# A change to a kernel

A Trainium2 kernel in raw Bass. Each change is traced through the code before it is run; then its result is given, and at the end why.

## The inputs

The reference program's inputs, by name, type and shape:

~~~text
L0_attn_x: float32 [32, 512, 256]
L0_attn_Wq: float32 [256, 256]
L0_attn_bq: float32 [256]
L0_attn_Wk: float32 [256, 256]
L0_attn_bk: float32 [256]
L0_attn_Wv: float32 [256, 256]
L0_attn_bv: float32 [256]
L0_attn_Wp: float32 [256, 256]
L0_attn_bp: float32 [256]
L0_attn_Wo: float32 [256, 256]
L0_attn_bo: float32 [256]
L0_attn_u: float32 [1, 16, 1, 16]
L0_attn_v: float32 [1, 16, 1, 16]
L0_ffn_gate_w: float32 [256, 8]
L0_ffn_w1: float32 [8, 256, 1024]
L0_ffn_w2: float32 [8, 1024, 256]
~~~

## The kernel

This version passes the check below. Parts that the changes do not touch are left out, as marked.

~~~python
from contextlib import ExitStack
import numpy as np
import concourse.bass as bass
from concourse import mybir
ALU = mybir.AluOpType
ACT = mybir.ActivationFunctionType
F32 = mybir.dt.float32
F32R = mybir.dt.float32r
BF16 = mybir.dt.bfloat16
AX_X = mybir.AxisListType.X
P = 128
D = 256
DC = D // P
B = 32
S = 512
TT = S // P
H = 16
HD = D // H
NQ = 4
QH = H // NQ
PH = 2
NP = H // PH
PR = PH * HD
COPIES = P // PR
NE = 8
F = 1024
FC = F // P
CAP = 2 * S // NE
HALF = B // 2
GB = 4
NG = B // GB
# ... lines 32 to 34 left out
def wait(eng, sem, value):
    if isinstance(value, int) and value <= 0:
        return
    eng.wait_ge(sem, value)
def wait_alone(eng, sem, value):
    wait(eng, sem, value)
    if not isinstance(value, int):
        eng.nop(nofuse=True)
# ... lines 43 to 54 left out
    def sb(self, name, shape, dt=F32):
        return self.ctx.enter_context(self.nc.sbuf_tensor(f"{self.phase}_{name}", shape, dt))
    def ps(self, name, shape):
        return self.ctx.enter_context(self.nc.psum_tensor(f"{self.phase}_{name}", shape, F32))
    def sem(self, name):
        return self.ctx.enter_context(self.nc.semaphore(f"{self.phase}_{name}"))
def shape_constants():
# ... lines 62 to 66 left out
    ident = np.eye(P, dtype=np.float32)
    slots = np.tile(np.arange(CAP, dtype=np.float32), (P, 1))
    slot_col = np.arange(P, dtype=np.float32).reshape(P, 1)
    keep = np.zeros((P, PH), np.float32)
    for hh in range(PH):
        for copy in range(COPIES):
            row = copy * PH * HD + HD * hh
            keep[row:row + HD, hh] = 1.0
    return sinusoid, ident, slots, slot_col, keep
def norm_phase(nc, x, gate_w, ident_d, xn_d, xt_d, gate):
    with ExitStack() as ctx:
        m = Memory(nc, ctx, "norm")
        ident = m.sb("ident", [P, P])
# ... lines 80 to 90 left out
        gp = m.ps("gp", [P, 2, S])
# ... lines 92 to 104 left out
        stored = [m.sem(f"stored{s}") for s in range(2)]
        with nc.Block() as block:
            @block.sync
            def _(sp):
                sp.dma_start(ident[:, :], ident_d).then_inc(const_in, 16)
                sp.dma_start(gw[:, :, :], gate_w.rearrange("(c p) e -> p c e", p=P)).then_inc(const_in, 16)
                def body(i):
                    for s in range(2):
# ... lines 113 to 116 left out
                        sp.dma_start(xt_d[bass.ds(b, 1)].rearrange("o p k c t -> p (o k) c t"), xts[:, s].bitcast(F32)).then_inc(stored[s], 16)
                first_apart(sp, B // 2, body)
                for s in range(2):
                    sp.wait_ge(stored[s], 32 * (B // 2))
            @block.gpsimd
            def _(pool):
                def body(i):
                    for s in range(2):
                        b = i * 2 + s
                        wait_alone(pool, normed, b - 1)
                        pool.dma_start(xin[:, s], x[bass.ds(b, 1)].rearrange("o (t p) d -> p (o t) d", p=P)).then_inc(x_in[s], 16)
                first_apart(pool, B // 2, body)
            @block.vector
            def _(dve):
# ... lines 131 to 134 left out
                dve.tensor_tensor(gws[:, 1], gw[:, :, :], gws[:, 0].bitcast(F32), ALU.subtract).then_inc(split, 1)
                def low_part(b, s):
                    dve.wait_ge(high, b + 1)
                    dve.tensor_tensor(xts[:, s, 1], tp[:, s], xts[:, s, 0].bitcast(F32), ALU.subtract).then_inc(low, 1)
                def body(i):
                    for s in range(2):
# ... lines 141 to 152 left out
                        wait(dve, stored[s], i * 32)
                        wait(dve, turned, b - 1)
                        for t in range(TT):
                            ins = dve.tensor_scalar(xn[:, s, t], xin[:, s, t], mv[:, s, t, 0:1], rstd[:, s, t:t + 1],
                                                    ALU.subtract, ALU.mult)
                        ins.then_inc(normed, 1)
# ... lines 159 to 161 left out
            def _(act):
                act.wait_ge(split, 1)
                def keep_scores(b, s):
                    act.wait_ge(scored, b + 1)
                    act.activation(gate[:, bass.ds(b, 1)], gp[:, s:s + 1, 0:TT * NE].rearrange("p o (t e) -> p o t e", e=NE),
                                   ACT.Copy).then_inc(kept, 1)
                def body(i):
                    for s in range(2):
# ... lines 170 to 173 left out
                        wait(act, stored[s], i * 32)
                        act.activation(xts[:, s, 0], tp[:, s], ACT.Copy).then_inc(high, 1)
# ... lines 176 to 181 left out
            def _(pe):
                pe.wait_ge(const_in, 32)
                pe.wait_ge(split, 3)
                def scores(b, s):
                    pe.wait_ge(low, b + 1)
                    wait(pe, kept, b - 1)
                    for t in range(TT):
                        for k, (w, a) in enumerate(SPLITS):
                            for c in range(DC):
                                ins = pe.matmul(gp[:, s, t * NE:(t + 1) * NE], xts[:, s, a, c, t * P:(t + 1) * P],
                                                gws[:, w, c, :], start=(k == 0 and c == 0), stop=(k == 2 and c == DC - 1))
                    ins.then_inc(scored, 1)
                def body(i):
                    for s in range(2):
# ... lines 196 to 198 left out
                        for c in range(DC):
                            for t in range(TT):
                                ins = pe.transpose(tp[:, s, c, t * P:(t + 1) * P], xn[:, s, t, c * P:(c + 1) * P], ident[:, :])
                        ins.then_inc(turned, 1)
                        if not (isinstance(i, int) and b == 0):
# ... lines 204 to 210 stand in the diff
        ident = m.sb("ident", [P, P])
        top = m.sb("top", [P, B * TT])
        den = m.sb("den", [P, B * TT])
        inv = m.sb("inv", [P, B * TT])
        probs = m.sb("probs", [P, B, TT, NE])
        by_tile = m.sb("by_tile", [P, TT, B, NE])
        rows = m.sb("rows", [P, 2, S])
# ... lines 218 to 221 left out
        order = m.sb("order", [P, 2, S])
        slot = m.sb("slot", [P, 2, S])
        slot_b = m.sb("slot_b", [P, 2, S], BF16)
        tp = m.ps("tp", [P, 2, S])
        tb = m.ps("tb", [P, 2, S])
# ... lines 227 to 233 stand in the diff
        slotted = m.sem("slotted")
        back = m.sem("back")
        stored = m.sem("stored")
        g3 = gate[:, :, :, :].rearrange("p b t e -> p (b t) e")
        p3 = probs[:, :, :, :].rearrange("p b t e -> p (b t) e")
        with nc.Block() as block:
# ... lines 240 to 248 stand in the diff
                dve.tensor_reduce(top[:, :], g3, AX_X, ALU.max).then_inc(step, 1)
                dve.wait_ge(step, 1)
                spread = top[:, :].unsqueeze(2).to_broadcast([P, B * TT, NE])
                dve.tensor_tensor(p3, g3, spread, ALU.subtract).then_inc(step, 1)
                dve.wait_ge(exped, 1)
                dve.tensor_reduce(den[:, :], p3, AX_X, ALU.add).then_inc(step, 1)
                dve.wait_ge(step, 3)
                dve.reciprocal(inv[:, :], den[:, :]).then_inc(step, 1)
                dve.wait_ge(step, 4)
                dve.tensor_tensor(by_tile[:, :, :, :].rearrange("p t b e -> p b t e"), probs[:, :, :, :],
                                  inv[:, :].rearrange("p (b t) -> p b t", t=TT).unsqueeze(3).to_broadcast([P, B, TT, NE]),
                                  ALU.mult).then_inc(step, 1)
                dve.wait_ge(turned, 1)
                for h in range(2):
                    dve.tensor_copy(rows[:, h], tp[:, h]).then_inc(row, 1)
                dve.wait_ge(row, 2)
                for k in range(CAP // 8):
                    for h in range(2):
                        src = rows if k == 0 else work
                        if k:
                            dve.wait_ge(taken[h], 2 * k)
                        dve.max(best[:, h], src[:, h]).then_inc(taken[h], 1)
                    for h in range(2):
                        src = rows if k == 0 else work
                        dve.wait_ge(taken[h], 2 * k + 1)
                        dve.match_replace(work[:, h], best[:, h], src[:, h], -1.0).then_inc(taken[h], 1)
                for h in range(2):
                    dve.wait_ge(taken[h], 2 * (CAP // 8))
                    dve.tensor_scalar(mask[:, h], work[:, h], 0.0, None, ALU.is_lt).then_inc(taken[h], 1)
                    dve.wait_ge(taken[h], 2 * (CAP // 8) + 1)
                    dve.tensor_tensor_scan(order[:, h], ones[:, :], mask[:, h], 0.0, ALU.mult, ALU.add).then_inc(taken[h], 1)
                    dve.wait_ge(taken[h], 2 * (CAP // 8) + 2)
                    dve.tensor_tensor(order[:, h], order[:, h], mask[:, h], ALU.mult).then_inc(taken[h], 1)
# ... lines 282 to 290 stand in the diff
                                    tb[:, h].rearrange("p (t b e) -> p t b e", t=TT, e=NE))
            @block.scalar
# ... lines 293 to 300 stand in the diff
                pe.wait_ge(step, 5)
                for h in range(2):
                    for t in range(TT):
                        ins = pe.transpose(tp[:, h, t * P:(t + 1) * P],
                                           by_tile[:, t, h * HALF:(h + 1) * HALF, :].rearrange("p b e -> p (b e)"), ident[:, :])
                ins.then_inc(turned, 1)
                pe.wait_ge(slotted, 2)
                for h in range(2):
# ... lines 309 to 315 stand in the diff
        xn = m.sb("xn", [P, 2, TT, D])
# ... lines 317 to 327 stand in the diff
        low = m.sem("low")
        picked = m.sem("picked")
        gathered = m.sem("gathered")
        out_a = m.sem("out_a")
        out_b = m.sem("out_b")
        stored = [m.sem(f"stored{s}") for s in range(2)]
        def compare(eng, t, s, b):
            return eng.tensor_tensor(pick[:, s, t],
                                     slots[:, :].unsqueeze(1).to_broadcast([P, NE, CAP]),
                                     slot_t[:, bass.ds(b, 1), t, :].rearrange("p o e -> p (o e)").unsqueeze(2).to_broadcast([P, NE, CAP]),
                                     ALU.is_equal)
        with nc.Block() as block:
            @block.sync
            def _(sp):
                sp.dma_start(slots[:, :], slots_d).then_inc(const_in, 16)
                def body(i):
                    for s in range(2):
                        b = i * 2 + s
                        wait_alone(sp, out_a, (b + 1) * 2)
                        wait_alone(sp, out_b, (b + 1) * 2)
# ... lines 348 to 356 stand in the diff
            def _(pool):
                def body(i):
                    for s in range(2):
                        b = i * 2 + s
                        wait_alone(pool, low, b - 1)
                        pool.dma_start(xn[:, s], xn_d[bass.ds(b, 1)].rearrange("o p t d -> p (o t) d")).then_inc(x_in[s], 16)
                first_apart(pool, B // 2, body)
            @block.vector
            def _(dve):
                dve.wait_ge(const_in, 16)
                def evacuate(b, s, turn):
                    wait(dve, stored[s], turn * 32)
                    for k in (0, 2):
                        dve.wait_ge(gathered, b * 4 + k + 1)
                        dve.tensor_copy(out[:, s, k // 2, 0:4], gp[:, s, k].rearrange("p (e k) -> p e k", e=4)).then_inc(out_a, 1)
                def body(i):
                    for s in range(2):
                        b = i * 2 + s
                        wait(dve, gathered, (b - 1) * 4)
                        for t in range(TT):
                            compare(dve, t, s, b).then_inc(picked, 1)
                        dve.wait_ge(high, b + 1)
# ... lines 379 to 387 stand in the diff
            def _(act):
                def evacuate(b, s, turn):
                    wait(act, stored[s], turn * 32)
                    for k in (1, 3):
                        act.wait_ge(gathered, b * 4 + k + 1)
                        act.activation(out[:, s, k // 2, 4:8], gp[:, s, k].rearrange("p (e k) -> p e k", e=4),
                                       ACT.Copy).then_inc(out_b, 1)
                def body(i):
                    for s in range(2):
# ... lines 397 to 399 left out
                        act.activation(xs[:, s, 0], xn[:, s], ACT.Copy).then_inc(high, 1)
# ... lines 401 to 405 left out
            def _(pe):
                def body(i):
                    for s in range(2):
                        b = i * 2 + s
                        pe.wait_ge(picked, (b + 1) * TT)
# ... lines 411 to 426 stand in the diff
                                                    pick[:, s, t, q * 4:(q + 1) * 4, :],
                                                    start=(t == 0 and a == 0), stop=(t == TT - 1 and a == 1))
                            ins.then_inc(gathered, 1)
                first_apart(pe, B // 2, body)
def attention_phase(nc, w, consts, xt_d, xs_d, att_d, sums_d):
    sin_d, ident_d, keep_d = consts
# ... lines 433 to 437 left out
    with ExitStack() as ctx:
        m = Memory(nc, ctx, "att")
        ident = m.sb("ident", [P, P])
# ... lines 441 to 446 left out
        bv = m.sb("bv", [P, D])
        wq = m.sb("wq", [P, 2, DC, NP, P], F32R)
        wk = m.sb("wk", [P, 2, DC, NP, P], F32R)
        wv = m.sb("wv", [P, 2, DC, D], F32R)
# ... lines 451 to 461 left out
        vst = m.sb("vst", [P, TT, D])
# ... lines 463 to 469 left out
        sp_ = m.ps("sp", [P, 2, S])
# ... lines 471 to 521 left out
        with nc.Block() as block:
            @block.sync
            def _(sp):
# ... lines 525 to 529 left out
                for copy in range(COPIES):
                    rows = slice(PR * copy, PR * (copy + 1))
# ... lines 532 to 547 left out
                def store_o(b, q):
                    wait_alone(sp, o_out, b * NQ + q + 1)
                    at = bass.ds(b + q // NQ, 1)
                    dst = att_d[at].rearrange("o (q h v) t -> (o q) v h t", q=NQ, h=QH)
                    for t in range(TT):
                        sp.dma_start(dst[q % NQ, :, :, t * P:(t + 1) * P], osb[32 * t:32 * t + HD, q % 2]).then_inc(o_stored[q % 2], 16)
                    for t in range(TT):
                        row = 32 * t + HD
# ... lines 556 to 565 left out
                def body(b):
                    first = isinstance(b, int) and b == 0
# ... lines 568 to 616 left out
            def _(act):
# ... lines 618 to 653 left out
                def values(b):
                    act.wait_ge(v_staged, b * 2 + 2)
                    wait(act, o_full, b * H)
                    for c in range(2):
                        ins = act.activation(val[:, 2 * c:2 * c + 2, :, 0:HD],
# ... lines 659 to 674 left out
                def body(b):
                    first = isinstance(b, int) and b == 0
# ... lines 677 to 706 left out
            def _(dve):
# ... lines 708 to 740 left out
                def add(b, k, t):
# ... lines 742 to 746 left out
                    dve.tensor_tensor_reduce(out=shared[:, k % 4, t], in0=sp_[:, t % 2], in1=shifted[:, k % NX, t], scale=1.0,
                                             scalar=NEG, op0=ALU.add, op1=ALU.max,
                                             accum_out=mx[:, k % 4, t:t + 1]).then_inc(added, 1)
# ... lines 750 to 760 left out
                def body(b):
                    first = isinstance(b, int) and b == 0
# ... lines 763 to 785 left out
            def _(pe):
                pe.wait_ge(const_in, 16 * CONST_LOADS)
                pe.wait_ge(set_hi, 3 * DC + 1)
                for q in range(NP):
                    wait(pe, p_lo, 2 * q)
                    for c in range(DC):
                        ins = pe.matmul(mp[:, :], wpd[:, c, q, :], sinus[:, c, :], start=(c == 0), stop=(c == DC - 1))
# ... lines 793 to 795 left out
                def project(weight, p, sem):
                    for k, (wi, xi) in enumerate(SPLITS):
                        for c in range(DC):
                            ins = pe.matmul(mp[:, :], weight[:, wi, c, p % NP, :], xt[:, xi, c, :],
# ... lines 800 to 811 left out
                def project_v(b, half, after, low):
                    pe.wait_ge(low, after)
                    wait(pe, v_staged, b * 2 + half)
                    for t in range(2):
                        tok = (2 * half + t) * P
                        for k, (wi, xi) in enumerate(SPLITS):
                            for c in range(DC):
                                ins = pe.matmul(mp[:, t * D:(t + 1) * D], xt[:, xi, c, tok:tok + P], wv[:, wi, c, :],
                                                start=(k == 0 and c == 0), stop=(k == 2 and c == DC - 1))
                    ins.then_inc(v_full, 1)
                def position(b, k, half):
# ... lines 823 to 826 left out
                    for t in range(2):
                        tok = (2 * half + t) * P
                        ins = pe.matmul(xp[:, t, :], qv[:, k % 4, tok:tok + P], pos[:, k // PH % NP, :], start=True, stop=True)
                    ins.then_inc(x_full, 1)
# ... lines 831 to 838 left out
                def turn(b, k, c):
# ... lines 840 to 845 left out
                    for t in range(TT):
                        ins = pe.transpose(tp[:, c % 2, t * P:(t + 1) * P], shared[:, k % 4, t, c * P:(c + 1) * P], ident[:, :])
                    ins.then_inc(t_full, 1)
                def times_values(b, k):
# ... lines 850 to 853 left out
                    for c in range(TT):
# ... lines 855 to 858 left out
                        for t in range(TT):
                            ins = pe.matmul(op[32 * t:32 * t + 32, k % QH * P:(k % QH + 1) * P], val[:, c, k % H, :],
                                            pt[:, k % 2, c, t * P:(t + 1) * P], start=(c == 0), stop=(c == TT - 1))
                    ins.then_inc(o_full, 1)
# ... lines 863 to 870 left out
                def body(b):
                    first = isinstance(b, int) and b == 0
                    last = isinstance(b, int) and b == B - 1
                    for k in range(H):
                        queries, keys = queries_at(k, last), keys_at(k, last)
                        half = values_at(k, last)
                        for t in range(TT):
                            if t:
                                content(b, k, t)
                            if not (first and k < LAG):
# ... lines 881 to 891 left out
                        if not (first and k < LAG):
                            times_values(b, k - LAG)
                content(0, 0, 0)
                ends_apart(pe, B, body)
                for k in range(LAG):
                    for t in range(TT):
                        turn(B, k - LAG, t)
# ... lines 899 to 905 stand in the diff
        w2s = m.sb("w2s", [P, FC, D])
        w1p = m.sb("w1p", [P, 2, DC, F], F32R)
        w2p = m.sb("w2p", [P, 2, FC, D], F32R)
        xf = m.sb("xf", [P, 2, DC, GB, CAP])
        xp = m.sb("xp", [P, 2, 2, DC, GB * CAP], F32R)
        hf = m.sb("hf", [P, 2, S])
        hp = m.sb("hp", [P, 2, 2, FC, S], F32R)
# ... lines 913 to 921 stand in the diff
        w1_in = m.sem("w1_in")
        w2_in = m.sem("w2_in")
        w1_high = m.sem("w1_high")
        w1_low = m.sem("w1_low")
# ... lines 926 to 935 left out
        y_out = m.sem("y_out")
        y_stored = [m.sem(f"y_stored{s}") for s in range(2)]
        with nc.Block() as block:
            @block.sync
            def _(sp):
                def load_w(e):
                    wait_alone(sp, w1_low, e)
                    sp.dma_start(w1s[:, :, :], w1[bass.ds(e, 1)].rearrange("o (c p) f -> p (o c) f", p=P)).then_inc(w1_in, 16)
                    wait_alone(sp, w2_low, e)
                    sp.dma_start(w2s[:, :, :], w2[bass.ds(e, 1)].rearrange("o (c p) d -> p (o c) d", p=P)).then_inc(w2_in, 16)
                def load_x(e, g):
                    t = e * NG + g
                    wait_alone(sp, x_low, t - 1)
# ... lines 949 to 965 stand in the diff
                sp.wait_ge(inv_stored, 16)
            @block.gpsimd
            def _(pool):
                def body(e):
                    for g in range(NG):
                        t = e * NG + g
                        wait_alone(pool, y_out, (t + 1) * GB)
                        pool.dma_start(y_d[g * GB:(g + 1) * GB, :, bass.ds(e, 1), :].rearrange("b p o d -> p (b o) d"),
                                       ys[:, g % 2]).then_inc(y_stored[g % 2], 16)
                ends_apart(pool, NE, body)
                for s in range(2):
                    wait_alone(pool, y_stored[s], NE * NG // 2 * 16)
            @block.scalar
            def _(act):
                def split_w(stage, parts, arrived, done, used, e, when):
                    act.wait_ge(arrived, (e + 1) * 16)
                    wait(act, used, when)
                    act.activation(parts[:, 0], stage[:, :, :], ACT.Copy).then_inc(done, 1)
                def split_x(e, g):
                    t = e * NG + g
                    act.wait_ge(x_in[g % 2], (e * (NG // 2) + g // 2 + 1) * 32)
                    wait(act, up_full, (t - 1) * FC)
                    act.activation(xp[:, g % 2, 0], xf[:, g % 2].rearrange("p c b k -> p c (b k)"), ACT.Copy).then_inc(x_high, 1)
                def body(e):
                    last = isinstance(e, int) and e == NE - 1
                    split_w(w1s, w1p, w1_in, w1_high, up_full, e, e * (NG * FC))
                    for g in range(NG):
                        t = e * NG + g
                        for f in range(FC):
                            act.wait_ge(up_full, t * FC + f + 1)
                            if f == 0:
                                wait(act, y_full, (t - 1) * GB)
# ... lines 998 to 1000 left out
                            if f == 2 and not (last and g == NG - 1):
                                split_x(e, g + 1)
                        if g == 0:
                            split_w(w2s, w2p, w2_in, w2_high, y_full, e, e * (NG * GB))
# ... lines 1005 to 1007 left out
            def _(dve):
                def split_x(e, g):
                    t = e * NG + g
                    dve.wait_ge(x_high, t + 1)
                    dve.tensor_tensor(xp[:, g % 2, 1], xf[:, g % 2].rearrange("p c b k -> p c (b k)"),
                                      xp[:, g % 2, 0].bitcast(F32), ALU.subtract).then_inc(x_low, 1)
                def y_evacuate(e, g, k):
                    t = e * NG + g
# ... lines 1016 to 1024 stand in the diff
                    dve.wait_ge(w1_high, e + 1)
                    dve.tensor_tensor(w1p[:, 1], w1s[:, :, :], w1p[:, 0].bitcast(F32), ALU.subtract).then_inc(w1_low, 1)
                    for g in range(NG):
                        t = e * NG + g
                        for f in range(FC):
                            dve.wait_ge(h_full, t * FC + f + 1)
                            dve.tensor_tensor(hp[:, g % 2, 1, f], hf[:, f % 2], hp[:, g % 2, 0, f].bitcast(F32),
                                              ALU.subtract).then_inc(h_low, 1)
                            if f == 2 and not (last and g == NG - 1):
# ... lines 1034 to 1047 stand in the diff
                    y_evacuate(NE, -1, k)
            @block.tensor
            def _(pe):
                def down(e, g, k, half):
                    t = e * NG + g
                    if half == 0:
# ... lines 1054 to 1056 left out
                        wait(pe, y_out, t * GB + k - 1)
                    for f in range(4 * half, 4 * half + 4):
                        for s, (hi, wi) in enumerate(SPLITS):
                            ins = pe.matmul(yp[:, k % 2, 0:D], hp[:, g % 2, hi, f, k * CAP:(k + 1) * CAP], w2p[:, wi, f, :],
                                            start=(f == 0 and s == 0), stop=(f == FC - 1 and s == 2))
                    if half == 1:
                        ins.then_inc(y_full, 1)
                def body(e):
                    first = isinstance(e, int) and e == 0
                    pe.wait_ge(w1_low, e + 1)
                    for g in range(NG):
                        t = e * NG + g
                        pe.wait_ge(x_low, t + 1)
                        for f in range(FC):
                            wait(pe, h_full, t * FC + f - 3)
                            for s, (wi, xi) in enumerate(SPLITS):
                                for c in range(DC):
                                    ins = pe.matmul(up[:, f % 4, :], w1p[:, wi, c, f * P:(f + 1) * P], xp[:, g % 2, xi, c, :],
                                                    start=(s == 0 and c == 0), stop=(s == 2 and c == DC - 1))
                            ins.then_inc(up_full, 1)
                            if not (first and g == 0):
                                down(e, g - 1, f // 2, f % 2)
                ends_apart(pe, NE, body)
                for k in range(GB):
                    down(NE, -1, k, 0)
                    down(NE, -1, k, 1)
def combine_phase(nc, x, Wo, bo, slot_col_d, slot_d, y_d, att_d, inv_d, out):
    with ExitStack() as ctx:
        m = Memory(nc, ctx, "out")
        wo = m.sb("wo", [P, DC, D])
        bob = m.sb("bob", [P, D])
        slot_col = m.sb("slot_col", [P, 1])
        srow = m.sb("srow", [P, 2, NE, S], BF16)
        hot = m.sb("hot", [P, 2, NE, S], F32R)
        y = m.sb("y", [P, 2, NE, D])
        yh = m.sb("yh", [P, 2, 2, NE, D], F32R)
        att = m.sb("att", [P, 2, DC, S])
        inv = m.sb("inv", [P, 2, DC, S])
        xi = m.sb("xi", [P, 2, TT, D])
        xb = m.sb("xb", [P, 2, TT, D])
        ffn = m.sb("ffn", [P, 2, TT, D], BF16)
        res = m.sb("res", [P, 2, TT, D])
        ap = m.ps("ap", [P, 2, 2, 2, D])
        fp = m.ps("fp", [P, 4, 2, D])
        const_in = m.sem("const_in")
        rows_in = [m.sem(f"rows_in{s}") for s in range(2)]
        y_in = [m.sem(f"y_in{s}") for s in range(2)]
        b_in = [m.sem(f"b_in{s}") for s in range(2)]
        placed = m.sem("placed")
# ... lines 1106 to 1114 left out
        stored = [m.sem(f"stored{s}") for s in range(2)]
        with nc.Block() as block:
            @block.sync
            def _(sp):
                sp.dma_start(slot_col[:, :], slot_col_d).then_inc(const_in, 16)
                sp.dma_start(wo[:, :, :], Wo.rearrange("(c p) n -> p c n", p=P)).then_inc(const_in, 16)
                sp.dma_start(bob[:, :], bo.partition_broadcast(P)).then_inc(const_in, 16)
                def body(i):
                    for s in range(2):
                        b = i * 2 + s
                        wait_alone(sp, y_low, b - 1)
                        sp.dma_start(y[:, s], y_d[bass.ds(b, 1)].rearrange("o p e d -> p (o e) d")).then_inc(y_in[s], 16)
                        wait_alone(sp, a_full, (b - 1) * 2)
                        sp.dma_start(att[:, s], att_d[bass.ds(b, 1)].rearrange("o (c p) t -> p (o c) t", p=P)).then_inc(b_in[s], 16)
                        for c in range(DC):
                            heads = inv_d[bass.ds(b, 1), c * (H // DC):(c + 1) * (H // DC)]
                            sp.dma_start(inv[:, s, c], heads.rearrange("o h t -> (o h) t").unsqueeze(1).to_broadcast([H // DC, HD, S])
                                         ).then_inc(b_in[s], 16)
                        wait_alone(sp, biased, b - 1)
                        sp.dma_start(xi[:, s], x[bass.ds(b, 1)].rearrange("o (t p) d -> p (o t) d", p=P)).then_inc(b_in[s], 16)
                first_apart(sp, B // 2, body)
            @block.gpsimd
            def _(pool):
                def load_rows(b, s):
                    wait_alone(pool, placed, (b - 1) * NE)
                    pool.dma_start(srow[:, s], slot_d[bass.ds(b * NE, NE)].rearrange("e t -> (e t)").partition_broadcast(P)
                                   .rearrange("p (e t) -> p e t", e=NE)).then_inc(rows_in[s], 16)
                load_rows(0, 0)
                pool.wait_ge(const_in, 48)
                def body(i):
                    last = isinstance(i, int) and i == B // 2 - 1
                    for s in range(2):
# ... lines 1147 to 1150 left out
                        pool.tensor_tensor(att[:, s], att[:, s], inv[:, s], ALU.mult).then_inc(divided, 1)
                        wait_alone(pool, a_out, (b - 1) * 2)
                        pool.tensor_tensor(xb[:, s], xi[:, s], bob[:, :].unsqueeze(1).to_broadcast([P, TT, D]), ALU.add).then_inc(biased, 1)
                ends_apart(pool, B // 2, body)
            @block.vector
            def _(dve):
                dve.wait_ge(const_in, 48)
                def finish(b, s, turn):
                    dve.wait_ge(biased, b + 1)
                    wait(dve, stored[s], turn * 16)
                    for k in range(2):
                        dve.wait_ge(a_full, b * 2 + k + 1)
                        dve.tensor_tensor(res[:, s, 2 * k:2 * k + 2], ap[:, s, k], xb[:, s, 2 * k:2 * k + 2], ALU.add).then_inc(a_out, 1)
                    dve.wait_ge(a_out, b * 2 + 2)
                    for k in range(2):
                        dve.wait_ge(f_out, b * 2 + k + 1)
                        dve.tensor_tensor(res[:, s, 2 * k:2 * k + 2], res[:, s, 2 * k:2 * k + 2],
                                          ffn[:, s, 2 * k:2 * k + 2], ALU.add).then_inc(summed, 1)
                def body(i):
                    for s in range(2):
                        b = i * 2 + s
                        dve.wait_ge(rows_in[s], (i + 1) * 16)
                        wait(dve, f_full, (b - 1) * 2)
                        for e in range(NE):
                            dve.tensor_scalar(hot[:, s, e], srow[:, s, e], slot_col[:, 0:1], None, ALU.is_equal).then_inc(placed, 1)
                        dve.wait_ge(y_high, b + 1)
                        dve.tensor_tensor(yh[:, s, 1], y[:, s], yh[:, s, 0].bitcast(F32), ALU.subtract).then_inc(y_low, 1)
# ... lines 1178 to 1182 left out
            def _(act):
                def evacuate(b, s):
                    wait(act, summed, (b - 1) * 2)
                    for k in range(2):
                        act.wait_ge(f_full, b * 2 + k + 1)
                        act.activation(ffn[:, s, 2 * k:2 * k + 2], fp[:, 2 * s + k], ACT.Copy).then_inc(f_out, 1)
                def store(b, s):
                    act.wait_ge(summed, (b + 1) * 2)
                    act.dma_start(out[bass.ds(b, 1)].rearrange("o (t p) d -> p (o t) d", p=P), res[:, s]).then_inc(stored[s], 16)
                def body(i):
                    first = isinstance(i, int)
                    for s in range(2):
# ... lines 1195 to 1197 left out
                        act.activation(yh[:, s, 0], y[:, s], ACT.Copy).then_inc(y_high, 1)
                        if not (first and b == 0):
                            evacuate(b - 1, 1 - s)
                        if not first:
# ... lines 1202 to 1206 left out
                for s in range(2):
                    act.wait_ge(stored[s], B // 2 * 16)
            @block.tensor
            def _(pe):
                pe.wait_ge(const_in, 48)
                def body(i):
                    for s in range(2):
# ... lines 1214 to 1217 left out
                        for k in range(2):
                            for t in range(2):
                                tok = (2 * k + t) * P
                                for c in range(DC):
                                    ins = pe.matmul(ap[:, s, k, t], att[:, s, c, tok:tok + P], wo[:, c], start=(c == 0), stop=(c == DC - 1))
                            ins.then_inc(a_full, 1)
                        wait(pe, f_out, (b - 1) * 2)
                        pe.wait_ge(placed, (b + 1) * NE)
                        pe.wait_ge(y_low, b + 1)
                        for k in range(2):
                            for t in range(2):
                                tok = (2 * k + t) * P
                                for e in range(NE):
                                    for part in range(2):
                                        ins = pe.matmul(fp[:, 2 * s + k, t], hot[:, s, e, tok:tok + P], yh[:, s, part, e],
                                                        start=(e == 0 and part == 0), stop=(e == NE - 1 and part == 1))
                            ins.then_inc(f_full, 1)
                first_apart(pe, B // 2, body)
def build(nc, x, Wq, bq, Wk, bk, Wv, bv, Wp, bp, Wo, bo, u, v, gate_w, w1, w2, out):
    names = ("sinusoid", "ident", "slots", "slot_col", "keep")
    c = {n: nc.inline_tensor(a, name=f"const_{n}").ap() for n, a in zip(names, shape_constants())}
# ... lines 1239 to 1260 stand in the diff
_OUTS = [((B, S, D), "float32")]
def kernel(**inputs):
    import numpy as _np
    import concourse.bacc as _bacc
    from concourse import mybir as _mybir
# ... lines 1266 to 1268 left out
    for name in _INS:
        a = _np.ascontiguousarray(inputs[name])
        arrays[f"in_{name}_dram"] = a
        args.append(nc.dram_tensor(f"in_{name}_dram", a.shape, _mybir.dt.from_np(a.dtype), kind="ExternalInput").ap())
    for i, (shape, dtype) in enumerate(_OUTS):
        dt = _mybir.dt.from_np(_np.dtype(dtype))
        args.append(nc.dram_tensor(f"out_{i}_dram", shape, dt, kind="ExternalOutput").ap())
# ... lines 1276 to 1279 left out
~~~

## The check

Each version is built for the chip and then run in the instruction-level simulator with its race detector on. The run must end, and the outputs must be finite and agree with the reference within bounds. A version can fail by a data race, a semaphore race, a deadlock, NaN or inf, wrong values, a read of memory that it has not written, or a refusal by the build. The simulator fills memory that was never written with NaN and refuses most reads of bytes that still belong to an earlier tile.

## Change 1, to the kernel above

~~~diff
--- before.py
+++ after.py
@@ -204,7 +204,7 @@
                             scores(b - 1, 1 - s)
                 first_apart(pe, B // 2, body)
                 scores(B - 1, 1)
-def route_phase(nc, ident_d, gate, slot_t, prob_t, slot_d):
+def route_phase(nc, ident_d, gate, slot_t, slot_d, prob_d):
     R = HALF * NE
     with ExitStack() as ctx:
         m = Memory(nc, ctx, "route")
@@ -227,7 +227,6 @@
         const_in = m.sem("const_in")
         step = m.sem("step")
         exped = m.sem("exped")
-        prob_high = m.sem("prob_high")
         turned = m.sem("turned")
         row = m.sem("row")
         taken = [m.sem(f"taken{h}") for h in range(2)]
@@ -240,9 +239,11 @@
             @block.sync
             def _(sp):
                 sp.dma_start(ident[:, :], ident_d).then_inc(const_in, 16)
+                wait_alone(sp, row, 2)
+                sp.dma_start(prob_d.rearrange("(h r) t -> r h t", h=2), rows[:, :, :]).then_inc(stored, 16)
                 wait_alone(sp, slotted, 2)
                 sp.dma_start(slot_d.rearrange("(h r) t -> r h t", h=2), slot_b[:, :, :]).then_inc(stored, 16)
-                wait_alone(sp, stored, 16)
+                wait_alone(sp, stored, 32)
             @block.vector
             def _(dve):
                 dve.memset(ones[:, :], 1.0)
@@ -282,9 +283,6 @@
                     dve.wait_ge(taken[h], 2 * (CAP // 8) + 3)
                     dve.tensor_scalar(slot_b[:, h], order[:, h], -1.0, None, ALU.add)
                     dve.tensor_scalar(slot[:, h], order[:, h], -1.0, None, ALU.add).then_inc(slotted, 1)
-                dve.wait_ge(prob_high, 1)
-                dve.tensor_tensor(prob_t[:, :, :, :, 1].rearrange("p b t e -> p t b e"), by_tile[:, :, :, :],
-                                  prob_t[:, :, :, :, 0].bitcast(F32).rearrange("p b t e -> p t b e"), ALU.subtract)
                 dve.wait_ge(back, 1)
                 for h in range(2):
                     dve.tensor_copy(slot_t[:, h * HALF:(h + 1) * HALF].rearrange("p b t e -> p t b e"),
@@ -293,8 +291,6 @@
             def _(act):
                 act.wait_ge(step, 2)
                 act.activation(p3, p3, ACT.Exp).then_inc(exped, 1)
-                act.wait_ge(step, 5)
-                act.activation(prob_t[:, :, :, :, 0].rearrange("p b t e -> p t b e"), by_tile[:, :, :, :], ACT.Copy).then_inc(prob_high, 1)
             @block.tensor
             def _(pe):
                 pe.wait_ge(const_in, 16)
@@ -309,7 +305,7 @@
                     for t in range(TT):
                         ins = pe.transpose(tb[:, h, t * P:(t + 1) * P], slot[:, h, t * P:(t + 1) * P], ident[:, :])
                 ins.then_inc(back, 1)
-def gather_phase(nc, slots_d, slot_t, prob_t, xn_d, xin_d, g_d):
+def gather_phase(nc, slots_d, slot_t, xn_d, xin_d):
     with ExitStack() as ctx:
         m = Memory(nc, ctx, "gather")
         slots = m.sb("slots", [P, CAP])
@@ -317,11 +313,7 @@
         xs = m.sb("xs", [P, 2, 2, TT, D], F32R)
         pick = m.sb("pick", [P, 2, TT, NE, CAP], F32R)
         out = m.sb("out", [P, 2, DC, NE, CAP])
-        weight = m.sb("weight", [P, B, NE])
         gp = m.ps("gp", [P, 2, 4, S])
-        w_full = m.sem("w_full")
-        w_out = m.sem("w_out")
-        w_stored = m.sem("w_stored")
         const_in = m.sem("const_in")
         x_in = [m.sem(f"x_in{s}") for s in range(2)]
         high = m.sem("high")
@@ -348,9 +340,6 @@
                         for c in range(DC):
                             sp.dma_start(xin_d[:, bass.ds(b, 1), :, c].rearrange("e o p k -> p (o e) k"), out[:, s, c]).then_inc(stored[s], 16)
                 first_apart(sp, B // 2, body)
-                sp.wait_ge(w_out, B)
-                sp.dma_start(g_d, weight[:, :, :]).then_inc(w_stored, 16)
-                sp.wait_ge(w_stored, 16)
                 for s in range(2):
                     sp.wait_ge(stored[s], 32 * (B // 2))
             @block.gpsimd
@@ -379,9 +368,6 @@
                         dve.tensor_tensor(xs[:, s, 1], xn[:, s], xs[:, s, 0].bitcast(F32), ALU.subtract).then_inc(low, 1)
                         if not (isinstance(i, int) and b == 0):
                             evacuate(b - 1, 1 - s, i + s - 1)
-                        dve.wait_ge(w_full, b + 1)
-                        dve.tensor_reduce(weight[:, bass.ds(b, 1), :].rearrange("p o e -> p (o e)"),
-                                          gp[:, s, 3, 0:2 * NE].rearrange("p (e k) -> p e k", k=2), AX_X, ALU.add).then_inc(w_out, 1)
                 first_apart(dve, B // 2, body)
                 evacuate(B - 1, 1, B // 2 - 1)
             @block.scalar
@@ -411,16 +397,8 @@
                         pe.wait_ge(low, b + 1)
                         wait(pe, out_a, (b - 1) * 2)
                         wait(pe, out_b, (b - 1) * 2)
-                        for e in range(NE):
-                            for t in range(TT):
-                                ins = pe.matmul(gp[:, s, 3, 2 * e:2 * e + 2], pick[:, s, t, e, :],
-                                                prob_t[:, bass.ds(b, 1), t, e, :].rearrange("p o k -> p (o k)"),
-                                                start=(t == 0), stop=(t == TT - 1))
-                        ins.then_inc(w_full, 1)
                         for k in range(4):
                             c, q = k // 2, k % 2
-                            if k == 3:
-                                pe.wait_ge(w_out, b + 1)
                             for t in range(TT):
                                 for a in range(2):
                                     ins = pe.matmul(gp[:, s, k], xs[:, s, a, t, c * P:(c + 1) * P],
@@ -899,7 +877,7 @@
                     times_values(B, k - LAG)
 CONST_LOADS = 3 + 4 + COPIES * 5 + 1
 SET_UP = 2 + 2 * DC + 1
-def ffn_phase(nc, w1, w2, xin_d, g_d, y_d, sums_d, inv_d):
+def ffn_phase(nc, w1, w2, xin_d, routes, y_d, sums_d, inv_d):
     with ExitStack() as ctx:
         m = Memory(nc, ctx, "ffn")
         w1s = m.sb("w1s", [P, DC, F])
@@ -913,9 +891,16 @@
         ys = m.sb("ys", [P, 2, GB, D])
         up = m.ps("up", [P, 4, S])
         yp = m.ps("yp", [P, 2, S])
-        weight = m.sb("weight", [P, B, NE])
+        slot_col_d, slot_d, prob_d = routes
+        slot_col = m.sb("slot_col", [P, 1])
+        srow = m.sb("srow", [P, 2, GB, S], BF16)
+        prow = m.sb("prow", [P, 2, GB, S])
+        placed = m.sb("placed", [P, S])
+        weight = m.sb("weight", [P, 2, GB])
         sums = m.sb("sums", [P, B * H * S // P])
-        weight_in = m.sem("weight_in")
+        col_in = m.sem("col_in")
+        rows_in = [m.sem(f"rows_in{s}") for s in range(2)]
+        weighed = m.sem("weighed")
         sums_in = m.sem("sums_in")
         inverted = m.sem("inverted")
         inv_stored = m.sem("inv_stored")
@@ -949,17 +934,24 @@
                     for c in range(DC):
                         sp.dma_start(xf[:, g % 2, c], xin_d[bass.ds(e, 1), g * GB:(g + 1) * GB, :, c].rearrange("o b p k -> p (o b) k")
                                      ).then_inc(x_in[g % 2], 16)
+                def load_rows(e, g):
+                    wait_alone(sp, weighed, (e * NG + g - 1) * GB)
+                    for src, dst in ((slot_d, srow), (prob_d, prow)):
+                        rows = src.rearrange("(b e) t -> b e t", e=NE)[g * GB:(g + 1) * GB, bass.ds(e, 1)]
+                        sp.dma_start(dst[:, g % 2], rows.rearrange("b o t -> (b o) t").unsqueeze(0).to_broadcast([P, GB, S])
+                                     ).then_inc(rows_in[g % 2], 16)
                 def body(e):
                     last = isinstance(e, int) and e == NE - 1
                     for g in range(NG):
                         load_x(e, g)
+                        load_rows(e, g)
                         if g == 4 and not last:
                             load_w(e + 1)
                         if g == 4 and isinstance(e, int) and e == 0:
                             sp.wait_ge(inverted, 1)
                             sp.dma_start(inv_d.rearrange(flat, g=P // B), sums[:, :]).then_inc(inv_stored, 16)
                 load_w(0)
-                sp.dma_start(weight[:, :, :], g_d).then_inc(weight_in, 16)
+                sp.dma_start(slot_col[:, :], slot_col_d).then_inc(col_in, 16)
                 flat = "b (g h) t -> (b g) (h t)"
                 sp.dma_start(sums[:, :], sums_d.rearrange(flat, g=P // B)).then_inc(sums_in, 16)
                 ends_apart(sp, NE, body)
@@ -1016,9 +1008,14 @@
                     dve.wait_ge(y_full, t * GB + k + 1)
                     if k == 0:
                         wait(dve, y_stored[g % 2], (e * (NG // 2) + g // 2) * 16)
-                    batch = g % NG * GB + k
-                    times = weight[:, batch, bass.ds(e + g // NG, 1)].to_broadcast([P, D])
-                    dve.tensor_tensor(ys[:, g % 2, k], yp[:, k % 2, 0:D], times, ALU.mult).then_inc(y_out, 1)
+                    dve.wait_ge(weighed, t * GB + k + 1)
+                    dve.tensor_scalar(ys[:, g % 2, k], yp[:, k % 2, 0:D], weight[:, g % 2, k:k + 1], None, ALU.mult).then_inc(y_out, 1)
+                def weigh(e, g, k):
+                    if k == 0:
+                        dve.wait_ge(rows_in[g % 2], (e * (NG // 2) + g // 2 + 1) * 32)
+                    wait(dve, weighed, (e * NG + g) * GB + k)
+                    dve.scalar_tensor_tensor(placed[:, :], srow[:, g % 2, k], slot_col[:, 0:1], prow[:, g % 2, k],
+                                             ALU.is_equal, ALU.mult, accum_out=weight[:, g % 2, k:k + 1]).then_inc(weighed, 1)
                 def body(e):
                     first = isinstance(e, int) and e == 0
                     last = isinstance(e, int) and e == NE - 1
@@ -1034,14 +1031,15 @@
                                 split_x(e, g + 1)
                             if f % 2 and not (first and g == 0):
                                 y_evacuate(e, g - 1, f // 2)
+                            if f % 2 == 0:
+                                weigh(e, g, f // 2)
                         if g == 0:
-                            if first:
-                                dve.wait_ge(weight_in, 16)
-                                dve.wait_ge(sums_in, 16)
                             dve.wait_ge(w2_high, e + 1)
                             dve.tensor_tensor(w2p[:, 1], w2s[:, :, :], w2p[:, 0].bitcast(F32), ALU.subtract).then_inc(w2_low, 1)
                         if g == 1 and first:
+                            dve.wait_ge(sums_in, 16)
                             dve.reciprocal(sums[:, :], sums[:, :]).then_inc(inverted, 1)
+                dve.wait_ge(col_in, 16)
                 split_x(0, 0)
                 ends_apart(dve, NE, body)
                 for k in range(GB):
@@ -1239,22 +1237,22 @@
     xn_d = nc.dram_tensor("xn_d", [B, P, TT, D], F32).ap()
     xt_d = nc.dram_tensor("xt_d", [B, P, 2, DC, S], F32).ap()
     slot_d = nc.dram_tensor("slot_d", [B * NE, S], BF16).ap()
-    g_d = nc.dram_tensor("g_d", [CAP, B, NE], F32).ap()
+    prob_d = nc.dram_tensor("prob_d", [B * NE, S], F32).ap()
     xin_d = nc.dram_tensor("xin_d", [NE, B, P, DC, CAP], F32).ap()
     y_d = nc.dram_tensor("y_d", [B, CAP, NE, D], F32).ap()
     xs_d = nc.dram_tensor("xs_d", [4, S * (S + 1)], F32).ap()
     att_d = nc.dram_tensor("att_d", [B, D, S], F32).ap()
     sums_d = nc.dram_tensor("sums_d", [B, H, S], F32).ap()
     inv_d = nc.dram_tensor("inv_d", [B, H, S], F32).ap()
-    with nc.sbuf_tensor("slot_t", [P, B, TT, NE], F32) as slot_t, nc.sbuf_tensor("prob_t", [P, B, TT, NE, 2], F32R) as prob_t:
+    with nc.sbuf_tensor("slot_t", [P, B, TT, NE], F32) as slot_t:
         with nc.sbuf_tensor("gate_scores", [P, B, TT, NE], F32) as gate:
             norm_phase(nc, x, gate_w, c["ident"], xn_d, xt_d, gate)
-            route_phase(nc, c["ident"], gate, slot_t, prob_t, slot_d)
-        gather_phase(nc, c["slots"], slot_t, prob_t, xn_d, xin_d, g_d)
+            route_phase(nc, c["ident"], gate, slot_t, slot_d, prob_d)
+        gather_phase(nc, c["slots"], slot_t, xn_d, xin_d)
     weights = {"Wq": Wq, "Wk": Wk, "Wv": Wv, "Wp": Wp, "bq": bq, "bk": bk, "bv": bv, "bp": bp,
                "u": u.rearrange("a h b p -> (a h b p)"), "v": v.rearrange("a h b p -> (a h b p)")}
     attention_phase(nc, weights, (c["sinusoid"], c["ident"], c["keep"]), xt_d, xs_d, att_d, sums_d)
-    ffn_phase(nc, w1, w2, xin_d, g_d, y_d, sums_d, inv_d)
+    ffn_phase(nc, w1, w2, xin_d, (c["slot_col"], slot_d, prob_d), y_d, sums_d, inv_d)
     combine_phase(nc, x, Wo, bo, c["slot_col"], slot_d, y_d, att_d, inv_d, out)
 _INS = ["L0_attn_x", "L0_attn_Wq", "L0_attn_bq", "L0_attn_Wk", "L0_attn_bk", "L0_attn_Wv", "L0_attn_bv", "L0_attn_Wp",
         "L0_attn_bp", "L0_attn_Wo", "L0_attn_bo", "L0_attn_u", "L0_attn_v", "L0_ffn_gate_w", "L0_ffn_w1", "L0_ffn_w2"]
~~~

### Trace

1. The diff, hunk by hunk.
- route_phase signature: `prob_t` goes, `prob_d` (DRAM, [256, 512]) comes; semaphore `prob_high` goes.
- route SP: a new DMA `rows` -> `prob_d` after `row` 2; the final wait on `stored` becomes 32.
- route DVE and ACT: both writes of `prob_t` go, with their waits on `prob_high` and `step` 5.
- gather: `weight`, `w_full`, `w_out`, `w_stored`, the weight matmuls into `gp[:, s, 3]`, the DVE reduce and the `g_d` store go.
- ffn: `slot_col`, `srow`, `prow`, `placed`, a two-slot `weight`, `col_in`, `rows_in[2]`, `weighed`; SP `load_rows`; DVE `weigh`; `y_evacuate` now uses `tensor_scalar`; the `sums_in` wait moves to g == 1.
- build: `prob_d` replaces `g_d`; `prob_t` is gone.

2. Route store. Is `rows` complete when it is read? `dve.tensor_copy(rows[:, h], tp[:, h]).then_inc(row, 1)` runs for h = 0 and 1, and SP waits for `row` 2. Later users of `rows` are `dve.max` and the k = 0 `match_replace`, which writes `work`, so nothing overwrites `rows` under the DMA. Partition r of half h holds batch h*16 + r//8, expert r%8, so DRAM row h*128 + r equals b*8 + e. Column t*128 + p is the token, as in `slot_d`. The two stores share `stored`, but only their full total, 32, is waited for. The Trainium skill's DMA page warns that intermediate values of a shared semaphore prove nothing; 32 needs both complete transfers, so the phase cannot end with `rows` or `slot_b` still being read.

3. Removed route work. `prob_high` had one increment and one wait, and both went. PE still waits for `step` 5 itself before reading `by_tile`. ACT keeps the Exp with `exped`, which DVE waits on. The dropped DVE subtraction incremented nothing, so the counts 1 to 5 of `step` stand.

4. Gather banks. The removed wait `pe.wait_ge(w_out, b + 1)` guarded bank 3 against the reduce, which is also gone. Does bank 3 of slot s stay safe? For b = 2, `wait(pe, out_a, (b - 1) * 2)` and the `out_b` twin need 2 each, which is batch 0 with k = 0, 2 by DVE and k = 1, 3 by ACT all evacuated. For b = 31 both need 60, batches 0 to 29, which covers the last user of slot 1 (b = 29). Each matmul group still begins with `start=(t == 0 and a == 0)` in its own bank.

5. Gather operands. `pick[:, s]` is rewritten after `gathered` (b-1)*4: at b = 2 that is 4, all of batch 0. The weight matmuls were the other readers of `pick` and are gone. SP's final waits now cover only `stored[s]` at 32*16, which matches two DMAs per batch over 16 batches per slot. Nothing prints a surviving use of `w_full` or `w_out`.

6. SBUF in ffn, in KiB per partition: `w1s` 8, `w2s` 8, `w1p` 16, `w2p` 16, `xf` 8, `xp` 16, `hf` 4, `hp` 64, `ys` 8, `sums` 8, giving 156. New: `srow` 8, `prow` 16, `placed` 2, and 36 bytes for `slot_col` and `weight`. About 182 in all, and the Trainium skill's SBUF page gives about 208 usable. `slot_t` has been released before attention. PSUM is unchanged at six banks.

7. `load_rows` shapes. Source: [4, 1, 512] with batch step 8*512, merged over a size-1 `o`, then a leading broadcast to [128, 4, 512]. Destination `dst[:, g % 2]` is [128, 4, 512] in the same dtype (BF16 to BF16, F32 to F32), so SP performs no cast. The outermost dimension is 128, and the last dimension is contiguous. With 512 runs of 1 or 2 KiB each, the 65,535 descriptor limit per engine is far away. A source may repeat elements. `prob_d` and `slot_d` were both landed before route ended.

8. `rows_in` counts. Each load adds 32. t = 0 (slot 0): DVE waits for 32. e = 0, g = 2: (0 + 1 + 1)*32 = 64, the second load of slot 0. e = 3, g = 5: (12 + 2 + 1)*32 = 480, the fifteenth load of slot 1. e = 7, g = 7: 1024, the 32nd. Can a later load fill an earlier count? Load t+2 waits for `weighed` (t+1)*4, which DVE reaches only after its `rows_in` wait for t. That same wait protects `srow` and `prow` against overwriting: load t = 2 waits for 4, all of group 0.

9. Could SP and DVE lock? DVE at group t, f = 0 needs `rows_in` of t. SP issues that after `load_x(t)`, needing `x_low` t-1, and after `weighed` (t-1)*4, meaning group t-2; all precede in DVE's order. At f = 2 DVE calls `split_x` for t+1, needing SP past `load_rows(t)` and into `load_x(t+1)`, which waits for `x_low` t, already made. At g = 4, `load_w(e + 1)` waits for `w1_low` and `w2_low` e+1, made no later than the end of g = 0, while SP's rows for g = 4 are already issued. The `inverted` wait there is met by DVE at g = 1, whose `sums_in` DMA was issued before the body. `col_in` is likewise issued before `load_x(0, 0)`. No cycle.

10. `weigh` hazards. `placed` is rewritten every call; `wait(dve, weighed, (e * NG + g) * GB + k)` requires all earlier calls complete: 0 is skipped at the first, 1 at k = 1, 4 at t = 1, 255 at the last. The read side: `dve.wait_ge(weighed, t * GB + k + 1)` in `y_evacuate` orders the accumulator write before its use as a scalar. The Vector page warns that same-engine order does not secure such a read; the wait does.

11. Can `weigh(t, k)` overwrite a `weight` column still being read? The slot's last reader is `y_evacuate(t-2, k)`. `weigh(t, 0)` follows `h_full` of up(t, 0), which PE issued after down(t-2, 3), which waited for `y_out` (t-2)*4 + 2: columns 0 and 1 read. `weigh(t, 1)` follows down(t-1, 0), with `y_out` (t-2)*4 + 3: column 1 covered. `weigh(t, 2)` follows down(t-1, 1), with all four. So semaphores carry the order too, provided `h_full` follows `up_full`, as ACT's `act.wait_ge(up_full, t * FC + f + 1)` shows; its incrementing line is left out.

12. Wraparound. At g = 0, `y_evacuate(e, -1, k)` has t = e*8 - 1 and slot -1 % 2 = 1, filled by group 7 of expert e-1. It runs while `weigh(e, 0, k)` writes slot 0. The tail with e = 8 uses t = 63, needing `weighed` 253 to 256; the last `weigh` gives 256.

13. Operands and values. `scalar_tensor_tensor` has two SBUF inputs starting at partition 0, a [P, 1] fp32 pointer scalar and fp32 outputs. Slots lie in -1 to 127, exact in BF16, so (srow == p) * prow has one nonzero element per filled slot. The result is right if `accum_out` sums over the row; the Trainium skill does not say which operation this instruction accumulates with. If it followed op1 (multiply), weights would be zero. That is the one open point; the printed lines do not decide it. `tensor_scalar` reads one PSUM input and an SBUF scalar, writing fp32 SBUF.

14. Weighing. No race, lock, unwritten read or space fault follows from the steps. The riskiest new access is the reuse of `weight`, ordered as in step 11, and of the row slots, closed by `wait_alone(sp, weighed, (e * NG + g - 1) * GB)`. A residual risk remains in the accumulator's operation, which would show as wrong values. The forecast is a pass.

Verdict before the run: it passes the check (chance of passing: 84 in 100).

### Result

The version passed the check.

## Why change 1 passed

A near version failed with a data race:

~~~text
RaceCondition: Single-core race (core 0)
WRITE(ffn_placed) without proper synchronization with prior op WRITE(ffn_placed) which is DVE instruction #8018, but this WRITE is only synchronized with DVE instructions through #8017.
[cut]
~~~

From that version to this one:

~~~diff
--- before.py
+++ after.py
@@ -1014,4 +1014,5 @@
                     if k == 0:
                         dve.wait_ge(rows_in[g % 2], (e * (NG // 2) + g // 2 + 1) * 32)
+                    wait(dve, weighed, (e * NG + g) * GB + k)
                     dve.scalar_tensor_tensor(placed[:, :], srow[:, g % 2, k], slot_col[:, 0:1], prow[:, g % 2, k],
                                              ALU.is_equal, ALU.mult, accum_out=weight[:, g % 2, k:k + 1]).then_inc(weighed, 1)
~~~

The easiest place to break is the scratch tile `placed`: one single-slot buffer that all 256 `weigh` calls write in full. `wait(dve, weighed, (e * NG + g) * GB + k)` makes each call wait for all earlier ones: 0 at the first (skipped), 1 at k = 1, 4 at t = 1, 255 at the last.

The near version lacks only that line. Its message reports a WRITE of `ffn_placed` against a prior WRITE, DVE #8018, with synchronization reaching only #8017. Both are likely two successive `weigh` calls, since only `scalar_tensor_tensor` writes `placed`; the message does not name the second instruction. No other printed wait replaces the line: `rows_in` counts DMAs and is waited for only at k = 0, and `y_evacuate(e, g - 1, ...)` waits for counts of the previous group.

The deciding rule comes from the message: two DVE writes to the same bytes need a completed semaphore wait or an explicit drain between them, and queue order is not enough. The Vector page states the related read-after-write case, not this one. No printed line reads `placed`, so damage on a chip in the near version is unproven and not run.

The values that matter, in `weight`, are guarded by `dve.wait_ge(weighed, t * GB + k + 1)`, and the row slots by `wait_alone(sp, weighed, (e * NG + g - 1) * GB)`.

The trace in hindsight. Step 10 decided it: it names the rewrite of `placed` and closes it with the wait that the near version lacks, with the counts 0, 1, 4 and 255 right. Step 14 nevertheless ranks `weight` and the row slots as riskiest. The recounts of `rows_in` (64, 480, 1024), of the 182 KiB and of `weighed` 253 to 256 hold. Step 11 leaned on a left-out increment of `h_full`. Step 13 left the accumulator's operation open; the pass settles in the simulator that it gives the intended row sum, and not on a chip.

To carry over. When a change adds a per-call DVE instruction with a full-size scratch output that is never read, check that each call waits for the previous call's completion, because the race detector compares writes of one engine too.
